# A change to a kernel

A Trainium2 kernel in raw Bass. Each change is traced through the code before it is run; then its result is given, and at the end why.

## The inputs

From the reference program:

~~~python
kernel_name = 'mk_adaln_ffn_d1_seqx_r2_9d275b'
~~~

The reference program's inputs, by name, type and shape:

~~~text
x: float32 [16, 512, 512]
fside_16xSxS_0: float32 [16, 512, 512]
cond_64: float32 [16, 64]
mask_BxS_bk0: bool [16, 512]
L0_cond_g_in: float32 [512]
L0_cond_null_attn_bias: float32 [16]
L0_cond_Wq: float32 [512, 1024]
L0_cond_Wkv: float32 [512, 128]
L0_cond_Wo: float32 [1024, 512]
L0_cond_g_out: float32 [512]
L0_ffn_norm_weight: float32 [512]
L0_ffn_router_weight: float32 [16, 512]
L0_ffn_router_bias: float32 [16]
L0_ffn_fc1_weight: float32 [16, 2048, 512]
L0_ffn_fc1_bias: float32 [16, 2048]
L0_ffn_fc2_weight: float32 [16, 512, 2048]
L0_ffn_fc2_bias: float32 [16, 512]
~~~

## The kernel

This version passes the check below. Parts that the changes do not touch are left out, as marked.

~~~python
from contextlib import ExitStack
import concourse.bass as bass
import concourse.mybir as mybir
from concourse.alu_op_type import AluOpType as ALU
F32 = mybir.dt.float32
F32R = mybir.dt.float32r
BF16 = mybir.dt.bfloat16
I32 = mybir.dt.int32
U32 = mybir.dt.uint32
U8 = mybir.dt.uint8
I16 = mybir.dt.int16
U16 = mybir.dt.uint16
ACT = mybir.ActivationFunctionType
AX_X = mybir.AxisListType.X
P = 128
B, S, D = 16, 512, 512
H, DH = 16, 64
E, F = 16, 2048
N = B * S
NT = N // P
QT = S // P
KD = D // P
KO = H * DH // P
CAP = N // E
CT = CAP // P
# ... lines 26 to 33 left out
DEPTH = 7
# ... lines 35 to 53 left out
    def __init__(self, eng, sem, base=0):
        self.eng, self.sem, self.base, self.n = eng, sem, base, 0
    def inc(self, instruction):
        instruction.then_inc(self.sem, 1)
        self.n += 1
    def wait(self):
        self.eng.wait_ge(self.sem, self.base + self.n)
    def step(self, instruction):
        self.inc(instruction)
        self.wait()
def f32(ap):
    return ap.bitcast(F32)
def spread(ap, shape):
    return ap.unsqueeze(len(ap.shape)).to_broadcast(shape)
def alone(eng, passed):
    eng.sem_inc(passed, 1)
def make_lists(nc, ctx, io, keep):
    with ExitStack() as scope:
        def sb(name, shape, dt=F32):
            return scope.enter_context(nc.sbuf_tensor("lists_" + name, shape, dt))
        def sem(name):
            return ctx.enter_context(nc.semaphore("lists_" + name))
# ... lines 76 to 81 left out
        zero = sb("zero", [P, NT * QT])
        rank_k = sb("rank_k", [P, NT * QT])
        slot = sb("slot", [P, 2])
# ... lines 85 to 92 left out
        begin = sb("begin", [P, NT])
# ... lines 94 to 223 left out
def attend(nc, ctx, io, keep):
    with ExitStack() as scope:
        def sb(name, shape, dt=F32):
            return scope.enter_context(nc.sbuf_tensor("attend_" + name, shape, dt))
        signals = keep["signals"]
        cleared = [s for name in list(ATTEND_SIGNALS)[:CLEARED] for s in signals[name]]
        def sem(name):
            return signals[name][0]
# ... lines 232 to 268 left out
        bank = [scope.enter_context(nc.psum_tensor(f"attend_bank{n}", [P, 512], F32)) for n in range(8)]
# ... lines 270 to 298 left out
        sum_kept, sum_ready, inv_ready, weight_ready, weight_turned, weight_copied = (
            sem(n) for n in ("sum_kept", "sum_ready", "inv_ready", "weight_ready", "weight_turned", "weight_copied"))
# ... lines 301 to 308 left out
        null_in, begun, passed = sem("null_in"), sem("begun"), sem("passed")
        CONSTANTS = 9
        ident, half = keep["ident"], keep["half"]
# ... lines 312 to 1068 left out
def route_and_experts(nc, ctx, io, keep):
    HALF = CAP // 2
    Q = FT // 2
    G = E * Q
    A11, A12, A22, S1, S2, S3, S4 = range(7)
    B11, B22, B21, T1, T3, T2, T4 = range(7)
    RAW_B12, RAW_B11, RAW_B22, RAW_B21 = range(4)
# ... lines 1076 to 1083 left out
    LA, LB = 32, CAP // 32
    WHOLE = 1.5 * 2 ** 23
    SOURCE, WEIGHT, TOKEN = range(3)
    with ExitStack() as scope:
        scope.enter_context(nc.allow_low_precision(reason="counts are whole numbers up to 1024"))
        def sb(name, shape, dt=F32):
            return scope.enter_context(nc.sbuf_tensor("experts_" + name, shape, dt))
        def sem(name):
            return ctx.enter_context(nc.semaphore("experts_" + name))
        def bank(name):
            return scope.enter_context(nc.psum_tensor("experts_" + name, [P, 512], F32))
        w1_raw = sb("w1_raw", [P, 2, 4, 2 * P])
        s_raw = sb("s_raw", [P, 2, 4, 2 * P])
        w1_hi = sb("w1_hi", [P, 2, 7, 2 * P], F32R)
        w1_lo = sb("w1_lo", [P, 2, 7, 2 * P], F32R)
# ... lines 1099 to 1107 left out
        x_hi = sb("x_hi", [P, 2, 7, 2, HALF], F32R)
        x_lo = sb("x_lo", [P, 2, 7, 2, HALF], F32R)
        x_raw = sb("x_raw", [P, 4, 2, HALF])
        b1 = sb("b1_sb", [P, E, FT])
        b1_now = sb("b1_now", [P, FT])
# ... lines 1113 to 1131 stand in the diff
        rows = sb("rows", [P, CT, D])
        y = sb("y_out", [P, CT, D])
        b_a, b_b, b_c = bank("b_a"), bank("b_b"), bank("b_c")
        b_y = [bank(f"b_y{c}") for c in range(CT)]
        b_turn = bank("b_turn")
        halves = [t[:, :, :].rearrange("p a b -> p (a b)")[:, n * W:(n + 1) * W] for t in (rows, y) for n in range(2)]
        halves += [x_raw[:, :, :, :].rearrange("p a k t -> p (a k t)")[:, n * W:(n + 1) * W] for n in range(2)]
        lg, val, zero, rank_e, mirror, key = halves
# ... lines 1140 to 1144 left out
        gate = sb("gate", [P, NT, E])
        rows_lg = lg.rearrange("p (t e) -> p t e", e=E)
# ... lines 1147 to 1153 stand in the diff
        ladder = sb("ladder", [P, 4])
# ... lines 1155 to 1159 left out
        base = sb("base", [P, 1])
# ... lines 1161 to 1163 left out
        same_i, same, before = p1_copy[:, 0:P].bitcast(I32), p1_copy[:, P:2 * P], p5_copy[:, 0:P]
        tile_id = sb("tile_id", [P, NT])
# ... lines 1166 to 1171 stand in the diff
            sem("iota_ready"), sem("same_int"), sem("same_ready"), sem("before_ready"))
# ... lines 1173 to 1176 left out
            sem("gt_ranked"), sem("eq_ranked"), sem("gt_summed"), sem("eq_summed"))
# ... lines 1178 to 1183 stand in the diff
        high = key.bitcast(I16).rearrange("p (w two) -> p w two", two=2)[:, :, 1]
# ... lines 1185 to 1194 left out
        s_done, w1_hi_done, w1_lo_done = sem("s_done"), sem("w1_hi_done"), sem("w1_lo_done")
        w2_hi_done, w2_lo_done = sem("w2_hi_done"), sem("w2_lo_done")
        product_done, copy_done, sum_done = sem("product_done"), sem("copy_done"), sem("sum_done")
        gelu_done, h_hi_done, h_lo_done = sem("gelu_done"), sem("h_hi_done"), sem("h_lo_done")
        fc2_done, y_ready, y_based, y_scaled, y_added = (
            sem("fc2_done"), sem("y_ready"), sem("y_based"), sem("y_scaled"), sem("y_added"))
        hot_step, hot_ready, list_summed, name_ready, list_ready, list_moved = (
            sem("hot_step"), sem("hot_ready"), sem("list_summed"), sem("name_ready"), sem("list_ready"),
            sem("list_moved"))
        meta_in, rows_in, rows_id_ready, next_ready = sem("meta_in"), sem("rows_in"), sem("rows_id_ready"), sem("next_ready")
        ids_ready, weight_ready = sem("ids_ready"), sem("weight_ready")
        x_turned, x_raw_ready, t_ready = sem("x_turned"), sem("x_raw_ready"), sem("t_ready")
        x_hi_ready, x_lo_ready = sem("x_hi_ready"), sem("x_lo_ready")
        passed, x_copied = sem("passed"), sem("x_copied")
        def side_of(tensor, side, blocks):
            return tensor[:, bass.ds(side, 1), blocks, :, :].rearrange("p o b k t -> p (o b k t)")
        with nc.Block() as block:
            @block.sync
            def _(sp):
# ... lines 1214 to 1220 left out
                def load_b2(e):
                    sp.wait_ge(y_based, CT + e * CT)
                    sp.dma_start(b2[:, :], io["b2"][bass.ds(e, 1), :].to_broadcast([P, D])).then_inc(b2_in, 16)
# ... lines 1224 to 1228 left out
                sp.dma_start(io["out"].rearrange("(a n) d -> a (n d)", a=16),
# ... lines 1230 to 1236 stand in the diff
                                 gate[:, :, :].rearrange("p (j l) c -> p l j c", l=L)[:, n, :, :]).then_inc(meta_out, 16)
                sp.wait_ge(w1_lo_done, 4)
# ... lines 1239 to 1261 left out
            def _(pool):
                def weight_sums(turn, g, slot):
                    pool.wait_ge(w1_in[slot], (turn + 1) * 16)
                    if not (isinstance(g, int) and g < 2):
                        pool.wait_ge(w1_lo_done, (g - 1) * 2)
                    alone(pool, passed)
                    a21, a11, a12, a22 = [w1_raw[:, slot, n, :] for n in range(4)]
                    s1, s2, s3, s4 = [s_raw[:, slot, n, :] for n in range(4)]
                    nc.gpsimd.tensor_tensor(s1, a21, a22, ALU.add).then_inc(s_done, 1)
                    nc.gpsimd.tensor_tensor(s3, a11, a21, ALU.subtract).then_inc(s_done, 1)
                    pool.wait_ge(s_done, g * 4 + 1)
                    nc.gpsimd.tensor_tensor(s2, s1, a11, ALU.subtract).then_inc(s_done, 1)
                    pool.wait_ge(s_done, g * 4 + 3)
                    nc.gpsimd.tensor_tensor(s4, a12, s2, ALU.subtract).then_inc(s_done, 1)
# ... lines 1276 to 1280 left out
                def fetch_meta(n):
                    pool.wait_ge(list_moved, (n + 1) * 16)
# ... lines 1283 to 1288 stand in the diff
                def fetch_rows(n):
                    pool.wait_ge(list_moved, (n + 1) * 16)
                    alone(pool, passed)
                    first = isinstance(n, int) and n == 0
                    if not first:
                        pool.wait_ge(x_turned, n * KD)
                        alone(pool, passed)
                    for c in range(CT):
                        pool.indirect_dma_start(rows[:, c, :], None, keep["xn_dram"],
                                                bass.IndirectOffsetOnAxis(ahead[:, SOURCE, c:c + 1], 0))\
# ... lines 1299 to 1308 stand in the diff
                    nc.gpsimd.tensor_copy(ids[:, :], next_ids[:, :]).then_inc(ids_ready, 1)
                    nc.gpsimd.tensor_copy(weight[:, :], next_weight[:, :]).then_inc(weight_ready, 1)
                    pool.wait_ge(weight_ready, n + 1)
# ... lines 1312 to 1319 left out
                pool.iota(same_i, [[1, P]], base=P, channel_multiplier=-1).then_inc(same_int, 1)
                pool.memset(zero, 0.0).then_inc(iota_ready, 1)
                pool.memset(share[:, :], -(CAP + 1.0) / L).then_inc(iota_ready, 1)
                pool.iota(tile_id[:, :], [[1, J], [J, L]], base=0, channel_multiplier=0,
                          allow_small_or_imprecise_dtypes=True).then_inc(iota_ready, 1)
                pool.iota(tile_ids[:, :], [[1, J], [J, L]], base=0, channel_multiplier=0,
# ... lines 1326 to 1334 stand in the diff
                pool.wait_ge(same_ready, 1)
                pool.affine_select(out=before, in_=same, compare_op=ALU.is_gt, fill=0.0, base=0,
# ... lines 1337 to 1352 stand in the diff
                    keep_ids(e + 1)
                    for q in range(3, Q + 2):
                        weight_sums(e * (Q // 2) + (q + 2) // 2, e * Q + (q + 2), q % 2)
# ... lines 1356 to 1369 left out
            def _(act):
# ... lines 1371 to 1373 left out
                def split_w1_sums(g, slot):
                    act.wait_ge(s_done, (g + 1) * 4)
                    nc.scalar.activation(w1_hi[:, slot, 3:7, :], s_raw[:, slot, :, :], ACT.Copy)\
                        .then_inc(w1_hi_done, 1)
                def x_copy(n, k, source):
                    first = RAW_B12 if k < 2 else RAW_B22
                    act.wait_ge(x_turned, n * KD + k + 1)
                    nc.scalar.activation(x_raw[:, first:first + 2, k % 2, :],
                                         source[:, :].rearrange("p (b t) -> p b t", t=HALF), ACT.Copy)\
                        .then_inc(x_raw_ready, 1)
                def split_x_raw(n, side):
                    act.wait_ge(x_raw_ready, (n + 1) * KD)
                    alone(act, passed)
                    nc.scalar.activation(side_of(x_hi, side, slice(B11, T1)),
                                         x_raw[:, RAW_B11:, :, :].rearrange("p b k t -> p (b k t)"), ACT.Copy)\
                        .then_inc(x_hi_ready, 1)
                def split_x_sums(n, side):
                    act.wait_ge(t_ready, (n + 1) * 8)
                    alone(act, passed)
                    nc.scalar.activation(side_of(x_hi, side, slice(T1, T4 + 1)),
                                         y[:, :, :].rearrange("p b n -> p (b n)"), ACT.Copy).then_inc(x_hi_ready, 1)
                def scale_row(n, c):
                    act.wait_ge(weight_ready, n + 1)
                    act.wait_ge(y_based, CT + n * CT + c + 1)
                    nc.scalar.activation(y[:, c, :], y[:, c, :], ACT.Copy, scale=weight[:, c:c + 1]).then_inc(y_scaled, 1)
# ... lines 1399 to 1409 stand in the diff
                        split_w1_sums(g + 1, 1 - slot)
                    act.wait_ge(product_done, g * 7 + 4)
                    nc.scalar.activation(u2_copy[:, :], b_a[:, 0:HALF], ACT.Copy).then_inc(copy_done, 1)
                    for extra in middle:
                        extra()
                    act.wait_ge(w2_in[slot], (turn + 1) * 16)
# ... lines 1416 to 1439 left out
                for n in range(ROUNDS):
# ... lines 1441 to 1444 left out
                    if n == 1:
                        nc.scalar.activation(low, low_bits, ACT.Copy, scale=UNIT).then_inc(low_ready, 1)
                    elif n == 6:
                        act.wait_ge(shifted, 4)
                        nc.scalar.activation(gate[:, :, :], gate[:, :, :], ACT.Exp).then_inc(exp_ready, 1)
                    elif n == 8:
# ... lines 1451 to 1464 stand in the diff
                        middle, end = (), ()
                        if q == 4:
                            middle = (lambda: x_copy(e + 1, 0, b_c),)
                            end = (lambda: x_copy(e + 1, 1, b_turn),)
                        elif q == 5:
                            middle = (lambda: x_copy(e + 1, 2, b_c),)
# ... lines 1471 to 1477 left out
                    period(e + 1, 0, e * Q + Q, e * (Q // 2) + Q // 2,
                           end=tuple(lambda c=c: scale_row(e, c) for c in range(CT)))
                for q in range(1, Q):
                    g = (E - 1) * Q + q
                    period(E - 1, q, g, g // 2, ahead=q < Q - 1)
                for c in range(CT):
# ... lines 1484 to 1514 stand in the diff
                    dve.wait_ge(name_ready, n + 1)
                    if not (isinstance(n, int) and n == 0):
                        dve.wait_ge(list_moved, n * 16)
                    tile, origin = [b_turn[0:LA, f * LB:(f + 1) * LB].rearrange("a (q c) -> a q c", c=CT) for f in range(2)]
                    part = name_f[:, :].rearrange("a (q c) -> a q c", c=CT)
                    for f, left, by, right in ((SOURCE, origin, P, part), (WEIGHT, part, NT, tile), (TOKEN, tile, P, part)):
# ... lines 1521 to 1532 stand in the diff
                def x_sum(out, k, left, right):
                    nc.vector.tensor_tensor(y[:, out - T1, k * HALF:(k + 1) * HALF], left, right, ALU.subtract)\
# ... lines 1535 to 1540 stand in the diff
                def x_others(n, k, source):
                    dve.wait_ge(x_raw_ready, n * KD + k + 3)
                    x_sum(T3, k, source[:, 0:HALF], x_raw[:, RAW_B12, k, :])
                    dve.wait_ge(t_ready, n * 8 + k + 1)
                    x_sum(T2, k, source[:, 0:HALF], sum_at(T1, k))
                    dve.wait_ge(t_ready, n * 8 + 4 + 3 * k)
                    x_sum(T4, k, source[:, HALF:CAP], sum_at(T2, k))
                def base_row(n, c):
                    dve.wait_ge(weight_ready, n + 1)
# ... lines 1550 to 1555 left out
                def period(q, g, ahead=True, middle=(), end=()):
                    slot = q % 2
                    dve.wait_ge(product_done, g * 7 + 3)
                    dve.wait_ge(copy_done, g * 3 + 1)
                    if not (isinstance(g, int) and g == 0):
                        dve.wait_ge(fc2_done, g)
                        dve.wait_ge(h_lo_done, g * 2)
# ... lines 1563 to 1569 stand in the diff
                        .then_inc(sum_done, 1)
                    dve.wait_ge(product_done, g * 7 + 6)
                    nc.vector.tensor_tensor(h[:, 1, HALF:CAP], p5_copy[:, :], b_a[:, 0:HALF], ALU.add)\
                        .then_inc(sum_done, 1)
                    dve.wait_ge(w2_hi_done, g + 1)
                    nc.vector.tensor_tensor(w2_lo[:, slot, :], w2_raw[:, slot, :], f32(w2_hi[:, slot, :]), ALU.subtract)\
                        .then_inc(w2_lo_done, 1)
                    dve.wait_ge(h_hi_done, g * 2 + 1)
                    nc.vector.tensor_tensor(h_lo[:, slot, 0, :], h[:, 0, :], f32(h_hi[:, slot, 0, :]),
                                            ALU.subtract).then_inc(h_lo_done, 1)
                    for extra in middle:
                        extra()
                    dve.wait_ge(h_hi_done, g * 2 + 2)
                    nc.vector.tensor_tensor(h_lo[:, slot, 1, :], h[:, 1, :], f32(h_hi[:, slot, 1, :]),
                                            ALU.subtract).then_inc(h_lo_done, 1)
                    for extra in end:
                        extra()
# ... lines 1587 to 1609 left out
                def sources():
                    dve.wait_ge(iota_ready, 9)
                    soft.inc(nc.vector.tensor_scalar(source[:, :], tile_id[:, :], -1.0, float(NONE), ALU.mult, ALU.add))
                    soft.wait()
                    soft.inc(nc.vector.tensor_tensor(source[:, :].rearrange("p (j l) -> p j l", l=L),
                                                     source[:, :].rearrange("p (j l) -> p j l", l=L),
                                                     keep["unseen"][:, :].rearrange("p (l j) -> p j l", j=J), ALU.mult))
                def from_where():
                    soft.wait()
# ... lines 1619 to 1625 stand in the diff
                def search(r):
# ... lines 1627 to 1657 left out
                step.inc(nc.vector.tensor_copy(ident_r[:, :], keep["ident"][:, :]))
# ... lines 1659 to 1702 left out
                def places(which, a):
                    turned = b_pos[a][:, :].rearrange("p (t e) -> p e t", e=E)
                    return nc.vector.tensor_scalar(place[:, which, tiles(a, 2)], turned[:, which, :],
                                                   CAP - (LB - 1) / 2.0, 1.0 / LB, ALU.add, ALU.mult)
                def digits(which):
                    step.step(nc.vector.tensor_scalar(pos_a[:, which, :], place[:, which, :], WHOLE, -WHOLE, ALU.add, ALU.add))
# ... lines 1709 to 1715 stand in the diff
                    step.inc(places(first, a))
                step.wait()
# ... lines 1718 to 1750 stand in the diff
                        middle, end = (), ()
# ... lines 1752 to 1757 stand in the diff
                            end = (lambda: x_first(e + 1, 1, b_turn),)
                        elif q == 5:
                            middle = (lambda: x_others(e + 1, 0, b_c),)
                            end = (lambda: x_others(e + 1, 1, b_turn),)
# ... lines 1762 to 1767 left out
                    period(0, e * Q + Q, middle=(lambda: base_row(e, 0),),
                           end=tuple(lambda c=c: base_row(e, c) for c in range(1, CT)))
                for q in range(1, Q):
                    period(q, (E - 1) * Q + q, ahead=q < Q - 1)
                for c in range(CT):
                    base_row(E - 1, c)
# ... lines 1774 to 1783 stand in the diff
                    if k == 0:
                        pe.wait_ge(rows_in, n * CT * 16)
                    for i, c in enumerate((2, 3, 0, 1)):
                        last = nc.tensor.transpose(target[:, i * P:(i + 1) * P], rows[:, c, k * P:(k + 1) * P],
                                                   keep["ident"][:, :])
                    last.then_inc(x_turned, 1)
                def product(target, slot, w, side, x, first, last_in):
                    for k in range(2):
                        cols = slice(k * P, (k + 1) * P)
                        left_hi, left_lo = w1_hi[:, slot, w, cols], w1_lo[:, slot, w, cols]
                        right_hi = x_hi[:, bass.ds(side, 1), x, k, :].rearrange("p o t -> p (o t)")
                        right_lo = x_lo[:, bass.ds(side, 1), x, k, :].rearrange("p o t -> p (o t)")
                        for i, (left, right) in enumerate(((left_hi, right_hi), (left_hi, right_lo), (left_lo, right_hi))):
                            last = nc.tensor.matmul(target[:, 0:HALF], left, right, start=first and k == 0 and i == 0,
                                                    stop=last_in and k == 1 and i == 2, skip_group_check=True)
                    last.then_inc(product_done, 1)
# ... lines 1800 to 1817 left out
                def period(e, q, g, side, rows=None, after_c0=None, after_p4=None, turned=None):
                    slot = q % 2
# ... lines 1820 to 1830 stand in the diff
                        turned()
                    product(b_c, slot, A12, side, B21, True, True)
                    if rows is not None:
                        fc2_first(rows[0], rows[1], g - 1)
                    pe.wait_ge(copy_done, g * 3 + 1)
                    product(b_a, slot, S2, side, T2, False, False)
                    if rows is not None:
                        fc2(*rows, 0, 1)
                    if after_c0 is not None:
                        after_c0()
                    pe.wait_ge(copy_done, g * 3 + 2)
                    product(b_b, slot, S4, side, B22, False, True)
                    pe.wait_ge(copy_done, g * 3 + 3)
                    product(b_a, slot, S3, side, T3, False, False)
                    if rows is not None:
                        fc2(*rows, 1, 1)
                        fc2(*rows, 0, 2)
                    pe.wait_ge(sum_done, g * 3 + 3)
                    product(b_a, slot, A22, side, T4, False, True)
                    if after_p4 is not None:
                        after_p4()
                    if rows is not None:
                        fc2(*rows, 1, 2)
                        fc2(*rows, 0, 3)
                        fc2(*rows, 1, 3)
# ... lines 1856 to 1892 left out
                for j in range(J):
                    if j % 4 == 0:
                        pe.wait_ge(flag_ready, j // 4 + 2)
                    last = nc.tensor.matmul(b_pos[j // 4][:, (j % 4) * P:(j % 4 + 1) * P], flag_e[:, j * P:(j + 1) * P],
                                            ident_r, start=False, stop=j % 4 == 3, skip_group_check=True)
                    if j % 4 == 3:
# ... lines 1899 to 1915 stand in the diff
                        after_c0, after_p4, turned = None, None, None
                        if q in (4, 5):
                            after_c0 = lambda: turn_next(e + 1, (q - 4) * 2, e * Q + q)
                            if q == 5:
                                turned = lambda: pe.wait_ge(t_ready, (e + 1) * 8 + 1)
# ... lines 1921 to 1936 left out
        def sb(name, shape, dt=F32):
            return ctx.enter_context(nc.sbuf_tensor(name, shape, dt))
        keep = {
            "ident": sb("ident", [P, P]),
            "logits": sb("logits", [P, NT + 1, E]),
            "unseen": sb("unseen_tiles", [P, NT]),
            "xn_filled": ctx.enter_context(nc.semaphore("xn_filled")),
            "xn_dram": nc.dram_tensor("xn_dram", [(NT + 1) * P, D], F32).ap(),
# ... lines 1945 to 2011 left out
~~~

## The check

Each version is built for the chip and then run in the instruction-level simulator with its race detector on. The run must end, and the outputs must be finite and agree with the reference within bounds. A version can fail by a data race, a semaphore race, a deadlock, NaN or inf, wrong values, a read of memory that it has not written, or a refusal by the build. The simulator fills memory that was never written with NaN and refuses most reads of bytes that still belong to an earlier tile.

## Change 1, to the kernel above

~~~diff
--- before.py
+++ after.py
@@ -1113,19 +1113,21 @@
         b2 = sb("b2_sb", [P, D])
         pos_a = sb("pos_a", [P, EP, NT], BF16)
         pos_b = sb("pos_b", [P, EP, NT], BF16)
-        ids_a = sb("ids_a", [P, LA, NT], BF16)
-        ids_b = sb("ids_b", [P, LB, NT], BF16)
+        ids_a = sb("ids_a", [P, LA], BF16)
+        ids_b = sb("ids_b", [P, LB], BF16)
         tile_ids = sb("tile_ids", [P, NT], BF16)
         from_ids = sb("from_ids", [P, NT], BF16)
         part_id = sb("part_id", [P, 1])
-        hot_a = sb("hot_a", [P, LA, NT], BF16)
-        named = sb("named", [P, 3, LB, NT], BF16)
+        hot_a = sb("hot_a", [P, NT, LA], BF16)
+        named = sb("named", [P, NT, 3, LB], BF16)
         list_i = sb("list_i", [LA, LB // CT, 3, CT], I32)
         name_f = sb("name_f", [LA, LB])
         ahead = sb("ahead", [P, 3, CT], U32)
         next_ids = sb("next_ids", [P, CT], U32)
         ids = sb("ids", [P, CT], U32)
         rows_meta = sb("rows_meta", [P, CT, E])
+        chosen_sum = sb("chosen_sum", [P, CT])
+        none_chosen = sb("none_chosen", [P, CT])
         next_weight = sb("next_weight", [P, CT])
         weight = sb("weight", [P, CT])
         warm = sb("warm", [P, 1])
@@ -1147,7 +1149,6 @@
         place = fine.rearrange("p (e t) -> p e t", t=NT)
         row_max = sb("row_max", [P, NT])
         row_sum = sb("row_sum", [P, NT])
-        none_sum = sb("none_sum", [P, NT])
         count_d = sb("count_d", [P, 4], F32R)
         count_a = sb("count_a", [P, 4], F32R)
         none4 = sb("none4", [P, 4])
@@ -1166,6 +1167,8 @@
         source = sb("source", [P, NT])
         b_val, b_pos = b_y[0:2], b_y[2:4]
         b_met, b_gt, b_eq = b_a, b_b, b_c
+        b_b11, b_b21, b_b12, b_b22 = b_y
+        hot_b = zero.bitcast(BF16)[:, 0:NT * LB].rearrange("p (t b) -> p t b", b=LB)
         lg_ready = sem("lg_ready")
         val_turned, val_ready, key_ready, low_ready = sem("val_turned"), sem("val_ready"), sem("key_ready"), sem("low_ready")
         iota_ready, same_int, same_ready, before_ready = (
@@ -1178,6 +1181,8 @@
         flag_ready, pos_turned, pos_read, meta_ready, meta_out = (
             sem("flag_ready"), sem("pos_turned"), sem("pos_read"), sem("meta_ready"), sem("meta_out"))
         r_step, r_soft = sem("r_step"), sem("r_soft")
+        first_hot, first_from, first_part = sem("first_hot"), sem("first_from"), sem("first_part")
+        first_hi, first_lo, weight_step = sem("first_hi"), sem("first_lo"), sem("weight_step")
         first_rows = [sem(f"first_rows{c}") for c in range(CT)]
         by_row = keep["logits"][:, 0:NT, :].rearrange("p (l j) e -> p j l e", j=J)
         lg_by_row = lg.rearrange("p (j l e) -> p j l e", l=L, e=E)
@@ -1230,7 +1235,7 @@
                              io["x"].rearrange("(a n) d -> a (n d)", a=16)).then_inc(x_copied, 16)
                 sp.wait_ge(w1_lo_done, 2)
                 load_w1(2, 0)
-                sp.wait_ge(meta_ready, 1)
+                sp.wait_ge(meta_ready, 2)
                 sp.wait_ge(x_turned, KD)
                 for n in range(L):
                     sp.dma_start(keep["meta_dram"].rearrange("(p t) c -> p t c", t=NT)[:, n * J:(n + 1) * J, :],
@@ -1283,6 +1288,9 @@
                     alone(pool, passed)
                     if isinstance(n, int) and n == 0:
                         pool.wait_ge(meta_out, 16 * L)
+                    else:
+                        pool.wait_ge(next_ready, 2 * n)
+                        alone(pool, passed)
                     for c in range(CT):
                         pool.indirect_dma_start(rows_meta[:, c, :], None, keep["meta_dram"],
                                                 bass.IndirectOffsetOnAxis(ahead[:, WEIGHT, c:c + 1], 0)).then_inc(meta_in, 16)
@@ -1299,10 +1307,6 @@
                             .then_inc(first_rows[c] if first else rows_in, 16)
                 def keep_ids(n):
                     nc.gpsimd.tensor_copy(next_ids[:, :], ahead[:, TOKEN, :]).then_inc(next_ready, 1)
-                    pool.wait_ge(meta_in, (n + 1) * CT * 16)
-                    alone(pool, passed)
-                    nc.gpsimd.tensor_copy(next_weight[:, :], rows_meta[:, :, bass.ds(n, 1)].rearrange("p c o -> p (c o)"))\
-                        .then_inc(next_ready, 1)
                 def adopt(n):
                     pool.wait_ge(next_ready, 2 * (n + 1))
                     alone(pool, passed)
@@ -1326,9 +1330,9 @@
                           allow_small_or_imprecise_dtypes=True).then_inc(iota_ready, 1)
                 pool.iota(part_id[:, :], [[1, 1]], base=0, channel_multiplier=1,
                           allow_small_or_imprecise_dtypes=True).then_inc(iota_ready, 1)
-                pool.iota(ids_a[:, :, :], [[1, LA], [0, NT]], base=0, channel_multiplier=0,
+                pool.iota(ids_a[:, :], [[1, LA]], base=0, channel_multiplier=0,
                           allow_small_or_imprecise_dtypes=True).then_inc(iota_ready, 1)
-                pool.iota(ids_b[:, :, :], [[2, LB], [0, NT]], base=1 - LB, channel_multiplier=0,
+                pool.iota(ids_b[:, :], [[2, LB]], base=1 - LB, channel_multiplier=0,
                           allow_small_or_imprecise_dtypes=True).then_inc(iota_ready, 1)
                 pool.memset(pos_a[:, E:EP, :], -1.0).then_inc(iota_ready, 1)
                 pool.memset(pos_b[:, E:EP, :], 0.0).then_inc(iota_ready, 1)
@@ -1337,16 +1341,23 @@
                                    pattern=[[1, P]], channel_multiplier=-1).then_inc(before_ready, 1)
                 weight_sums(0, 0, 0)
                 weight_sums(0, 1, 1)
+                for a in range(2):
+                    half = slice(a * NT // 2, (a + 1) * NT // 2)
+                    pool.wait_ge(first_hot, a + 1)
+                    alone(pool, passed)
+                    nc.gpsimd.tensor_tensor(named[:, half, 1, :], hot_b[:, half, :],
+                                            from_ids[:, half].unsqueeze(2).to_broadcast([P, NT // 2, LB]),
+                                            ALU.mult).then_inc(first_from, 1)
                 move_list(0)
                 fetch_rows(0)
+                weight_sums(1, 2, 0)
                 fetch_meta(0)
                 keep_ids(0)
+                weight_sums(1, 3, 1)
+                pool.wait_ge(x_copied, 16)
                 adopt(0)
                 move_list(1)
-                weight_sums(1, 2, 0)
                 fetch_meta(1)
-                pool.wait_ge(x_copied, 16)
-                weight_sums(1, 3, 1)
                 weight_sums(2, 4, 0)
                 with pool.Fori(0, E - 1) as e:
                     fetch_rows(e + 1)
@@ -1399,11 +1410,21 @@
                 def adopt_b1(e):
                     nc.scalar.activation(b1_now[:, :], b1[:, bass.ds(e, 1), :].rearrange("p o f -> p (o f)"), ACT.Copy)\
                         .then_inc(b1_ready, 1)
-                def period(e, q, g, turn, ahead=True, middle=(), end=()):
+                def first_split(out, source):
+                    nc.scalar.activation(side_of(x_hi, 0, slice(out, out + 1)), source, ACT.Copy).then_inc(first_hi, 1)
+                def first_sum_split(out, ready):
+                    act.wait_ge(t_ready, ready)
+                    first_split(out, y[:, out - T1, :])
+                def first_raw(out, source):
+                    nc.scalar.activation(x_raw[:, out, :, :].rearrange("p k t -> p (k t)"), source, ACT.Copy)\
+                        .then_inc(x_raw_ready, 2)
+                def period(e, q, g, turn, ahead=True, begin=(), middle=(), end=()):
                     slot = q % 2
                     act.wait_ge(product_done, g * 7 + 1)
                     nc.scalar.activation(p1_copy[:, :], b_a[:, 0:HALF], ACT.Copy).then_inc(copy_done, 1)
-                    act.wait_ge(product_done, g * 7 + 2)
+                    for extra in begin:
+                        extra()
+                    act.wait_ge(product_done, 3 if isinstance(g, int) and g == 0 else g * 7 + 2)
                     nc.scalar.activation(p5_copy[:, :], b_b[:, 0:HALF], ACT.Copy).then_inc(copy_done, 1)
                     if ahead:
                         split_w1_raw(turn + (1 if q % 2 else 0), 1 - slot)
@@ -1451,14 +1472,27 @@
                         split_w1_raw(0, 0)
                     elif n == 9:
                         split_w1_sums(0, 0)
-                for k in range(KD):
-                    x_copy(0, k, b_y[k])
-                split_x_raw(0, 0)
-                split_x_sums(0, 0)
+                for a in range(2):
+                    half = slice(a * NT // 2, (a + 1) * NT // 2)
+                    act.wait_ge(first_hot, a + 1)
+                    nc.scalar.activation(named[:, half, 2, :], hot_b[:, half, :], ACT.Copy, scale=part_id[:, 0:1])\
+                        .then_inc(first_part, 1)
                 act.wait_ge(b1_in, 16)
                 nc.scalar.activation(warm[:, :], b1[:, 0, 0:1], ACT.Gelu).then_inc(passed, 1)
                 adopt_b1(0)
-                period(0, 0, 0, 0)
+                act.wait_ge(x_turned, 1)
+                first_split(B11, b_b11[:, :])
+                act.wait_ge(x_turned, 2)
+                first_split(B21, b_b21[:, :])
+                first_raw(RAW_B11, b_b11[:, :])
+                act.wait_ge(x_turned, 3)
+                first_raw(RAW_B12, b_b12[:, :])
+                first_sum_split(T1, 2)
+                first_sum_split(T2, 4)
+                def first_b22():
+                    act.wait_ge(x_turned, 4)
+                    first_split(B22, b_b22[:, :])
+                period(0, 0, 0, 0, begin=(first_b22, lambda: first_sum_split(T3, 6), lambda: first_sum_split(T4, 8)))
                 with act.Fori(0, E - 1) as e:
                     side = act.snap((e + 1) % 2)
                     for q in range(1, Q):
@@ -1484,31 +1518,60 @@
                     scale_row(E - 1, c)
             @block.vector
             def _(dve):
-                def split_w1(g, slot):
-                    dve.wait_ge(w1_hi_done, g * 2 + 1)
-                    nc.vector.tensor_tensor(w1_lo[:, slot, 0:3, :], w1_raw[:, slot, 1:4, :], f32(w1_hi[:, slot, 0:3, :]),
-                                            ALU.subtract).then_inc(w1_lo_done, 1)
-                    dve.wait_ge(w1_hi_done, g * 2 + 2)
-                    nc.vector.tensor_tensor(w1_lo[:, slot, 3:7, :], s_raw[:, slot, :, :], f32(w1_hi[:, slot, 3:7, :]), ALU.subtract).then_inc(w1_lo_done, 1)
+                def split_w1(g, slot, part):
+                    dve.wait_ge(w1_hi_done, g * 2 + part + 1)
+                    of, source = ((slice(0, 3), w1_raw[:, slot, 1:4, :]), (slice(3, 7), s_raw[:, slot, :, :]))[part]
+                    nc.vector.tensor_tensor(w1_lo[:, slot, of, :], source, f32(w1_hi[:, slot, of, :]), ALU.subtract)\
+                        .then_inc(w1_lo_done, 1)
+                def digit(of, n, tiles, times):
+                    return of[:, bass.ds(n, 1), tiles].rearrange("p o t -> p t o")\
+                        .to_broadcast([P, tiles.stop - tiles.start, times])
                 def hot(n, part):
                     if part == 0:
-                        if not (isinstance(n, int) and n == 0):
-                            dve.wait_ge(list_summed, n)
-                        nc.vector.tensor_tensor(hot_a[:, :, :], pos_a[:, bass.ds(n, 1), :].to_broadcast([P, LA, NT]),
-                                                ids_a[:, :, :], ALU.is_equal).then_inc(hot_step, 1)
+                        dve.wait_ge(list_summed, n)
+                        nc.vector.tensor_tensor(hot_a[:, :, :], digit(pos_a, n, slice(0, NT), LA),
+                                                ids_a[:, :].unsqueeze(1).to_broadcast([P, NT, LA]),
+                                                ALU.is_equal).then_inc(hot_step, 1)
                     elif part == 1:
-                        nc.vector.tensor_tensor(named[:, 2, :, :], pos_b[:, bass.ds(n, 1), :].to_broadcast([P, LB, NT]),
-                                                ids_b[:, :, :], ALU.is_equal).then_inc(hot_step, 1)
+                        nc.vector.tensor_tensor(named[:, :, 2, :], digit(pos_b, n, slice(0, NT), LB),
+                                                ids_b[:, :].unsqueeze(1).to_broadcast([P, NT, LB]),
+                                                ALU.is_equal).then_inc(hot_step, 1)
                     elif part == 2:
-                        dve.wait_ge(hot_step, n * 4 + 2)
+                        dve.wait_ge(hot_step, (n - 1) * 4 + 2)
                         for f, numbers in ((0, tile_ids), (1, from_ids)):
-                            nc.vector.tensor_tensor(named[:, f, :, :], named[:, 2, :, :],
-                                                    numbers[:, :].unsqueeze(1).to_broadcast([P, LB, NT]),
+                            nc.vector.tensor_tensor(named[:, :, f, :], named[:, :, 2, :],
+                                                    numbers[:, :].unsqueeze(2).to_broadcast([P, NT, LB]),
                                                     ALU.mult).then_inc(hot_step, 1)
                     else:
-                        dve.wait_ge(hot_step, n * 4 + 4)
-                        nc.vector.tensor_scalar(named[:, 2, :, :], named[:, 2, :, :], part_id[:, :], None,
+                        dve.wait_ge(hot_step, (n - 1) * 4 + 4)
+                        nc.vector.tensor_scalar(named[:, :, 2, :], named[:, :, 2, :], part_id[:, :], None,
                                                 ALU.mult).then_inc(hot_ready, 1)
+                def first_list(a):
+                    half = slice(a * NT // 2, (a + 1) * NT // 2)
+                    nc.vector.tensor_tensor(hot_b[:, half, :], digit(pos_b, 0, half, LB),
+                                            ids_b[:, :].unsqueeze(1).to_broadcast([P, NT // 2, LB]),
+                                            ALU.is_equal).then_inc(first_hot, 1)
+                    nc.vector.tensor_tensor(hot_a[:, half, :], digit(pos_a, 0, half, LA),
+                                            ids_a[:, :].unsqueeze(1).to_broadcast([P, NT // 2, LA]),
+                                            ALU.is_equal).then_inc(hot_ready, 1)
+                    dve.wait_ge(first_hot, a + 1)
+                    nc.vector.tensor_tensor(named[:, half, 0, :], hot_b[:, half, :],
+                                            tile_ids[:, half].unsqueeze(2).to_broadcast([P, NT // 2, LB]),
+                                            ALU.mult).then_inc(hot_ready, 1)
+                def weigh(n):
+                    dve.wait_ge(meta_in, (n + 1) * CT * 16)
+                    nc.vector.tensor_reduce(chosen_sum[:, :], rows_meta[:, :, :], AX_X, ALU.add).then_inc(weight_step, 1)
+                    dve.wait_ge(weight_step, n * 4 + 1)
+                    nc.vector.tensor_scalar(none_chosen[:, :], chosen_sum[:, :], 0.0, None, ALU.is_equal).then_inc(weight_step, 1)
+                    dve.wait_ge(weight_step, n * 4 + 2)
+                    nc.vector.tensor_tensor(chosen_sum[:, :], chosen_sum[:, :], none_chosen[:, :], ALU.add).then_inc(weight_step, 1)
+                    dve.wait_ge(weight_step, n * 4 + 3)
+                    nc.vector.reciprocal(chosen_sum[:, :], chosen_sum[:, :]).then_inc(weight_step, 1)
+                    dve.wait_ge(weight_step, n * 4 + 4)
+                    if not (isinstance(n, int) and n == 0):
+                        dve.wait_ge(weight_ready, n)
+                    nc.vector.tensor_tensor(next_weight[:, :], rows_meta[:, :, bass.ds(n, 1)].rearrange("p c o -> p (c o)"),
+                                            chosen_sum[:, :], ALU.mult).then_inc(next_ready, 1)
                 def name(n):
                     dve.wait_ge(list_summed, n + 1)
                     nc.vector.tensor_copy(name_f[:, :], b_turn[0:LA, 2 * LB:3 * LB]).then_inc(name_ready, 1)
@@ -1521,12 +1584,12 @@
                         nc.vector.scalar_tensor_tensor(list_i[:, :, f, :], left, float(by), right, ALU.mult, ALU.add)\
                             .then_inc(list_ready, 1)
                 def split_x_raw(n, side):
-                    dve.wait_ge(x_hi_ready, n * 2 + 1)
+                    dve.wait_ge(x_hi_ready, (n - 1) * 2 + 1)
                     nc.vector.tensor_tensor(side_of(x_lo, side, slice(B11, T1)),
                                             x_raw[:, RAW_B11:, :, :].rearrange("p b k t -> p (b k t)"),
                                             f32(side_of(x_hi, side, slice(B11, T1))), ALU.subtract).then_inc(x_lo_ready, 1)
                 def split_x_sums(n, side):
-                    dve.wait_ge(x_hi_ready, n * 2 + 2)
+                    dve.wait_ge(x_hi_ready, (n - 1) * 2 + 2)
                     nc.vector.tensor_tensor(side_of(x_lo, side, slice(T1, T4 + 1)),
                                             y[:, :, :].rearrange("p b n -> p (b n)"),
                                             f32(side_of(x_hi, side, slice(T1, T4 + 1))), ALU.subtract).then_inc(x_lo_ready, 1)
@@ -1535,6 +1598,12 @@
                         .then_inc(t_ready, 1)
                 def sum_at(n, k):
                     return y[:, n - T1, k * HALF:(k + 1) * HALF]
+                def first_sum(out, left, right):
+                    nc.vector.tensor_tensor(y[:, out - T1, :], left, right, ALU.subtract).then_inc(t_ready, 2)
+                def first_low(out, source, ready):
+                    dve.wait_ge(first_hi, ready)
+                    nc.vector.tensor_tensor(side_of(x_lo, 0, slice(out, out + 1)), source,
+                                            f32(side_of(x_hi, 0, slice(out, out + 1))), ALU.subtract).then_inc(first_lo, 1)
                 def x_first(n, k, source):
                     dve.wait_ge(x_raw_ready, n * KD + k + 1)
                     x_sum(T1, k, source[:, 0:HALF], x_raw[:, RAW_B11, k, :])
@@ -1563,7 +1632,8 @@
                     nc.vector.tensor_tensor(h[:, 0, 0:HALF], p1_copy[:, :], b_c[:, 0:HALF], ALU.add)\
                         .then_inc(sum_done, 1)
                     if ahead:
-                        split_w1(g + 1, 1 - slot)
+                        for part in range(2):
+                            split_w1(g + 1, 1 - slot, part)
                     dve.wait_ge(product_done, g * 7 + 5)
                     dve.wait_ge(copy_done, g * 3 + 3)
                     nc.vector.tensor_tensor(h[:, 0, HALF:CAP], u2_copy[:, :], b_b[:, 0:HALF], ALU.add)\
@@ -1619,7 +1689,7 @@
                     soft.inc(nc.vector.tensor_tensor(from_ids[:, :], source[:, :], tile_id[:, :], ALU.add))
                 def shares():
                     dve.wait_ge(iota_ready, 9)
-                    soft.inc(nc.vector.tensor_scalar(ids_b[:, :, :], ids_b[:, :, :], 1.0 / (2 * LB), None, ALU.mult))
+                    soft.inc(nc.vector.tensor_scalar(ids_b[:, :], ids_b[:, :], 1.0 / (2 * LB), None, ALU.mult))
                 beside = {0: (highest, 0), 1: (highest, 1), 2: (shift, 0), 3: (shift, 1), 4: (shift, 2), 5: (shift, 3), 6: (sources,), 7: (from_where,),
                           8: (total, 0), 9: (total, 1), 10: (invert,), 11: (normalise, 0), 12: (normalise, 1),
                           13: (normalise, 2), 14: (normalise, 3), 15: (shares,)}
@@ -1709,7 +1779,7 @@
                     step.step(nc.vector.tensor_tensor(pos_b[:, which, :], place[:, which, :], pos_a[:, which, :], ALU.subtract))
                 def chosen(a):
                     held = gate[:, tiles(a, 2), :].rearrange("p t e -> p (t e)")
-                    step.inc(nc.vector.scalar_tensor_tensor(held, b_pos[a][:, :], 0.0, held, ALU.is_lt, ALU.mult))
+                    nc.vector.scalar_tensor_tensor(held, b_pos[a][:, :], 0.0, held, ALU.is_lt, ALU.mult).then_inc(meta_ready, 1)
                 first, others = slice(0, 1), slice(1, E)
                 for a in range(2):
                     dve.wait_ge(pos_turned, a + 1)
@@ -1718,33 +1788,44 @@
                 soft.wait()
                 digits(first)
                 dve.sem_inc(y_based, CT)
-                for part in range(4):
-                    hot(0, part)
-                split_w1(0, 0)
+                for a in range(2):
+                    first_list(a)
+                split_w1(0, 0, 0)
                 name(0)
                 for a in range(2):
                     step.inc(places(others, a))
                 for a in range(2):
                     chosen(a)
                 step.wait()
+                dve.wait_ge(meta_ready, 2)
                 dve.sem_inc(pos_read, 1)
                 digits(others)
-                for part in range(4):
-                    hot(1, part)
-                step.step(nc.vector.tensor_reduce(row_sum[:, :], gate[:, :, :], AX_X, ALU.add))
-                step.step(nc.vector.tensor_scalar(none_sum[:, :], row_sum[:, :], 0.0, None, ALU.is_equal))
-                step.step(nc.vector.tensor_tensor(row_sum[:, :], row_sum[:, :], none_sum[:, :], ALU.add))
-                step.step(nc.vector.reciprocal(row_sum[:, :], row_sum[:, :]))
-                nc.vector.tensor_tensor(gate[:, :, :], gate[:, :, :], spread(row_sum[:, :], [P, NT, E]), ALU.mult)\
-                    .then_inc(meta_ready, 1)
+                split_w1(0, 0, 1)
+                hot(1, 0)
+                hot(1, 1)
+                first_low(B11, b_b11[:, :], 1)
+                first_low(B21, b_b21[:, :], 2)
+                dve.wait_ge(x_turned, 3)
+                dve.wait_ge(x_raw_ready, 2)
+                first_sum(T1, b_b12[:, :], x_raw[:, RAW_B11, :, :].rearrange("p k t -> p (k t)"))
+                dve.wait_ge(x_turned, 4)
+                dve.wait_ge(t_ready, 2)
+                first_sum(T2, b_b22[:, :], y[:, T1 - T1, :])
+                first_low(T1, y[:, T1 - T1, :], 3)
+                dve.wait_ge(x_raw_ready, 4)
+                first_sum(T3, b_b22[:, :], x_raw[:, RAW_B12, :, :].rearrange("p k t -> p (k t)"))
+                dve.wait_ge(t_ready, 4)
+                first_sum(T4, b_b21[:, :], y[:, T2 - T1, :])
+                first_low(T2, y[:, T2 - T1, :], 4)
+                first_low(B22, b_b22[:, :], 5)
+                first_low(T3, y[:, T3 - T1, :], 6)
+                first_low(T4, y[:, T4 - T1, :], 7)
+                dve.sem_inc(y_based, CT)
+                period(0, 0)
+                hot(1, 2)
+                hot(1, 3)
+                weigh(0)
                 name(1)
-                for k in range(2):
-                    x_first(0, k, b_y[k])
-                for k in range(2):
-                    x_others(0, k, b_y[2 + k])
-                split_x_raw(0, 0)
-                split_x_sums(0, 0)
-                period(0, 0)
                 with dve.Fori(0, E - 1) as e:
                     side = dve.snap((e + 1) % 2)
                     for q in range(1, Q):
@@ -1752,6 +1833,7 @@
                         if q == 2:
                             end = (lambda: hot(e + 2, 0), lambda: hot(e + 2, 1))
                         elif q == 3:
+                            middle = (lambda: weigh(e + 1),)
                             end = (lambda: hot(e + 2, 2), lambda: hot(e + 2, 3))
                         elif q == 4:
                             middle = (lambda: x_first(e + 1, 0, b_c),)
@@ -1774,10 +1856,17 @@
             @block.tensor
             def _(pe):
                 def make_list(n):
-                    pe.wait_ge(hot_ready, n + 1)
+                    first = isinstance(n, int) and n == 0
+                    if not first:
+                        pe.wait_ge(hot_ready, 4 + n)
                     for t in range(NT):
-                        last = nc.tensor.matmul(b_turn[0:LA, 0:3 * LB], hot_a[:, :, t],
-                                                named[:, :, :, t].rearrange("p f b -> p (f b)"),
+                        if first and t % (NT // 2) == 0:
+                            half = t // (NT // 2) + 1
+                            pe.wait_ge(hot_ready, 2 * half)
+                            pe.wait_ge(first_from, half)
+                            pe.wait_ge(first_part, half)
+                        last = nc.tensor.matmul(b_turn[0:LA, 0:3 * LB], hot_a[:, t, :],
+                                                named[:, t, :, :].rearrange("p f b -> p (f b)"),
                                                 start=(t == 0), stop=(t == NT - 1))
                     last.then_inc(list_summed, 1)
                 def turn(n, k, target):
@@ -1820,11 +1909,11 @@
                     if rows is not None:
                         pe.wait_ge(gelu_done, g * 3)
                     if q == 0:
-                        pe.wait_ge(x_lo_ready, e * 2 + 1)
+                        pe.wait_ge(x_lo_ready, (e - 1) * 2 + 1)
                     pe.wait_ge(w1_lo_done, g * 2 + 1)
                     product(b_a, slot, A11, side, B11, True, False)
                     if q == 0:
-                        pe.wait_ge(x_lo_ready, e * 2 + 2)
+                        pe.wait_ge(x_lo_ready, (e - 1) * 2 + 2)
                     pe.wait_ge(w1_lo_done, g * 2 + 2)
                     product(b_b, slot, S1, side, T1, True, False)
                     if turned is not None:
@@ -1899,17 +1988,38 @@
                         last.then_inc(pos_turned, 1)
                 pe.sem_inc(fc2_done, 1)
                 make_list(0)
+                for c in range(CT):
+                    if c == 2:
+                        pe.wait_ge(pos_read, 1)
+                    pe.wait_ge(first_rows[c], 16)
+                    for k in range(KD):
+                        target = ((b_b11, b_b21), (b_b12, b_b22))[c // 2][k // 2]
+                        at = (k % 2) * HALF + (c % 2) * P
+                        last = nc.tensor.transpose(target[:, at:at + P], rows[:, c, k * P:(k + 1) * P], keep["ident"][:, :])
+                        if c % 2 == 1 and k % 2 == 1:
+                            last.then_inc(x_turned, 1)
+                pe.wait_ge(w1_lo_done, 1)
+                pe.wait_ge(first_lo, 1)
+                product(b_a, 0, A11, 0, B11, True, False)
+                pe.wait_ge(first_lo, 2)
+                product(b_c, 0, A12, 0, B21, True, True)
+                pe.wait_ge(w1_lo_done, 2)
+                pe.wait_ge(first_lo, 3)
+                product(b_b, 0, S1, 0, T1, True, False)
+                pe.wait_ge(copy_done, 1)
+                pe.wait_ge(first_lo, 4)
+                product(b_a, 0, S2, 0, T2, False, False)
+                pe.wait_ge(copy_done, 2)
+                pe.wait_ge(first_lo, 5)
+                product(b_b, 0, S4, 0, B22, False, True)
+                pe.wait_ge(copy_done, 3)
+                pe.wait_ge(first_lo, 6)
+                product(b_a, 0, S3, 0, T3, False, False)
+                pe.wait_ge(sum_done, 3)
+                pe.wait_ge(first_lo, 7)
+                product(b_a, 0, A22, 0, T4, False, True)
                 pe.wait_ge(list_ready, 3)
                 make_list(1)
-                pe.wait_ge(pos_read, 1)
-                for i, c in enumerate((0, 1, 2, 3)):
-                    pe.wait_ge(first_rows[c], 16)
-                    for k in range(KD):
-                        last = nc.tensor.transpose(b_y[k][:, (c + 2) % 4 * P:((c + 2) % 4 + 1) * P],
-                                                   rows[:, c, k * P:(k + 1) * P], keep["ident"][:, :])
-                        if c == CT - 1:
-                            last.then_inc(x_turned, 1)
-                period(0, 0, 0, 0)
                 with pe.Fori(0, E - 1) as e:
                     side = pe.snap(e % 2)
                     for q in range(1, Q):
~~~

### Trace

1. Hunks in order.
- Buffers: `ids_a`/`ids_b` become 2-D, `hot_a`/`named` become tile-major, `chosen_sum`/`none_chosen` are added and `none_sum` is removed.
- Aliases: `b_b11, b_b21, b_b12, b_b22 = b_y`, and `hot_b` over `zero`. Six semaphores are added.
- SP: `meta_ready` is awaited at 2.
- Pool: `fetch_meta` waits `next_ready`, `keep_ids` loses the weight copy, `first_from` products are added, and the start is reordered.
- ACT: `first_split`, `first_raw`, `first_sum_split`, `first_part`, and `begin` hooks.
- DVE: `split_w1` in parts, `hot` re-laid, `first_list`, `weigh`, `first_sum`, `first_low`, `chosen` on `meta_ready`, a second `dve.sem_inc(y_based, CT)`, and `period(0, 0)` moved.
- PE: `make_list` waits, `x_lo_ready` offsets, transposes by c, and an inlined first period.

2. Shapes. CAP = 8192/16 = 512, CT = 4, NT = 64, LB = 16, LA = 32, HALF = 256. `hot_a` keeps 2048 elements and `named` keeps 64·3·16 = 3072. `ids_a` and `ids_b` shrink; the two new [P, 4] tensors add 32 bytes, against 256 saved on `none_sum`. `digit` turns [P,1,n] into [P,n,1], broadcast to [P,n,times], which matches `hot_a[:, half, :]`. Pool touches only SBUF in its new multiply. Space and operands close.

3. Does `hot_b` collide with T1? `zero` is the first 1024 words of `y`; `hot_b` takes 1024 bf16, or 512 words, which is exactly `y[:,0,:]`, the home of T1. Its readers are DVE itself, Pool (`first_from`) and ACT (`first_part`). `first_sum(T1, …)` runs after `dve.wait_ge(x_turned, 3)`. PE raises that after `make_list(0)`, which waited `first_from` 2 and `first_part` 2. The readers are therefore done. The last readers of `zero` during the search are left out.

4. List counts. `first_list` gives `hot_ready` 2 per half, so 4; `hot(1, 3)` makes 5, and `make_list(1)` waits 4 + 1 = 5. For n = 2 the wait is 6. `hot(1, …)` waits `hot_step` at 2 and then 4, now counting from round 1. `hot(1,0)` waits `list_summed` 1 before overwriting `hot_a`. Consistent.

5. Meta and weights. `chosen` gives `meta_ready` 2, and SP waits 2 plus `x_turned` 4. PE increments at (c=1, k=1), (1,3), (3,1), (3,3), so 4 in all. `weigh(0)` waits `meta_in` 64 and steps through 1..4. `next_ready` gets one from Pool and one from DVE per round. `adopt(0)` waits 2, and only `keep_ids(0)` and `weigh(0)` can have fired, since `fetch_meta(1)` stands later in Pool's queue. `fetch_meta(1)` waits 2, which protects `rows_meta`. `weigh(1)` waits `weight_ready` 1 before rewriting `next_weight`. In the middle, `adopt(e+1)` needs 2(e+2), again one pair per round. The ownership of these bytes holds.

6. Can the start deadlock? Pool waits `first_hot` 1 and 2, both raised early by DVE. DVE `name(0)` waits `list_summed` 1, which PE gives after both halves. Pool's `weight_sums(1, 2, 0)` needs `w1_lo_done` 2 from `split_w1(0, 0, 1)`, which depends on nothing later from Pool. DVE `first_low(B22, …, 5)` needs ACT's `first_b22`, which follows `product_done` 1; PE needs only `first_lo` 1 for that. T3 and T4 need `t_ready` 6 and 8, which DVE raises before waiting `first_hi` 5. `x_raw_ready` reaches 2+2 = 4 = KD and `t_ready` reaches 8, so the later round bases agree. ACT waits `product_done` 3 for `b_b`, and S1 is indeed third. No cycle appears in the printed lines.

7. Who reads a PSUM bank beside whom? ACT issues `first_split(B11, b_b11)`, `first_split(B21, b_b21)`, then `first_raw(RAW_B11, b_b11[:, :])`. DVE issues `first_low(B11, b_b11[:, :], 1)` after `first_hi` ≥ 1 only. Nothing orders ACT's second read of `b_b11` against DVE's read of it. Likewise, after `x_turned` 4, ACT runs `first_split(B22, b_b22)` while DVE runs `first_sum(T2, b_b22[:, :], …)`; neither waits for the other. The Trainium skill's page on PSUM says that two engines on one bank and quadrant at once collide, reads against reads included. This is an overlap possible in time; whether the simulator reports two reads is not shown.

8. Is the extra `y_based` bump harmless? The passing code has one `dve.sem_inc(y_based, CT)` after `digits(first)`, and that line stays. The change adds a second before `period(0, 0)`. So `y_based` is 8, not 4, before any `base_row`. The printed consumers are unchanged: `act.wait_ge(y_based, CT + n * CT + c + 1)` and `sp.wait_ge(y_based, CT + e * CT)`. The waits fit one increment per `base_row` on top of one CT; the increment itself is in left-out lines.

9. Follow n = 0. `scale_row(0, c)` waits 5, 6, 7, 8 for c = 0..3. All are met by the second bump, before `base_row(0, 0)`. Its other wait, `weight_ready` 1, comes from `adopt(0)`, also earlier. ACT then reads and writes `y[:, c, :]` in the period that follows fc2 of expert 0. DVE's `base_row(0, c)` for c = 1..3 is issued at the end of its own `period(0, e * Q + Q, …)`, after `h_lo` work, with no wait on ACT's scale. Two engines access `y[:, c, :]`, and the only semaphore between them is satisfied early. The same holds in a middle round: n = 7 waits 4+28+c+1, reached one whole round ahead. In the last, `scale_row(15, c)` waits 69..72, when the count is already 72 after `base_row(14, 3)`.

10. The same offset hits `b2`. `load_b2(1)` waits 8, met before `base_row(0, 0)` reads expert 0's `b2`. That wait then no longer orders the DMA write of `b2` after that read. Where SP calls it is left out, but the printed wait no longer protects the read.

11. Remaining: `place` is written by `places(others, a)` and read by `digits(others)`. Formerly the transposes came after `make_list(1)`, and so after those digits; now they come before it. If `fine` lies in `x_raw` or `x_hi`, ACT's early writes would touch it. The line that places `fine` is left out, so nothing is concluded.

12. Weighing. Build limits, deadlock and round counts look sound. The doubled `y_based` increment removes the ordering between `base_row` and `scale_row` in every round. That is certain on any schedule for a detector that follows ordering. The unordered ACT/DVE use of `b_b11` and `b_b22` comes earlier in time and is of the same class. Wrong values would follow, but the race should be reported first. The forecast is a data race.

Verdict before the run: it fails with a data race (chance of passing: 6 in 100).

### Result

The version failed with a data race.

~~~text
PsumBankConflict: PSUM bank conflict (core 0): DVE READ(experts_b_y0) and the earlier Activation READ(experts_b_y0) both use PSUM bank 3, partitions 0-31, and nothing orders them: the earlier instruction is Activation instruction #719 and engine DVE is only synchronized with Activation instructions through #717.
Prior Instruction I-8009 : ACT Activation out=[dt.float32@experts_x_raw_set+512:[[2048, 128], [1, 512]]] in=[dt.float32@experts_b_y0_set:[[512, 128], [1, 512]], 0, 1, 0] func=ActivationFunctionType.Copy  update:S[experts_x_raw_ready]+=2
Current Instruction I-8952 : DVE TensorTensor wait:S[experts_first_hi]>=1 out=[dt.float32r@experts_x_lo_set:[[7168, 128], [1, 512]]] in=[dt.float32@experts_b_y0_set:[[512, 128], [1, 512]], dt.float32@experts_x_hi_set:[[7168, 128], [1, 512]]] op=AluOpType.subtract  update:S[experts_first_lo]++1
~~~

## Trying a fix

Step 7 found it: Activation #719 is `first_raw(RAW_B11, ...)`, unordered with DVE's `first_low(B11, ...)`, which `first_hi` 1 synchronizes only through #717, on `experts_b_y0`, bank 3. The repair must order shared reads of `b_b11`, `b_b12`, `b_b22`, and drop step 8's duplicate `y_based` increment.

~~~diff
--- before.py
+++ after.py
@@ -1482,8 +1482,8 @@
                 adopt_b1(0)
                 act.wait_ge(x_turned, 1)
+                first_raw(RAW_B11, b_b11[:, :])
                 first_split(B11, b_b11[:, :])
                 act.wait_ge(x_turned, 2)
                 first_split(B21, b_b21[:, :])
-                first_raw(RAW_B11, b_b11[:, :])
                 act.wait_ge(x_turned, 3)
                 first_raw(RAW_B12, b_b12[:, :])
@@ -1492,4 +1492,5 @@
                 def first_b22():
                     act.wait_ge(x_turned, 4)
+                    act.wait_ge(t_ready, 6)
                     first_split(B22, b_b22[:, :])
                 period(0, 0, 0, 0, begin=(first_b22, lambda: first_sum_split(T3, 6), lambda: first_sum_split(T4, 8)))
@@ -1807,5 +1808,5 @@
                 first_low(B21, b_b21[:, :], 2)
                 dve.wait_ge(x_turned, 3)
-                dve.wait_ge(x_raw_ready, 2)
+                dve.wait_ge(x_raw_ready, 4)
                 first_sum(T1, b_b12[:, :], x_raw[:, RAW_B11, :, :].rearrange("p k t -> p (k t)"))
                 dve.wait_ge(x_turned, 4)
@@ -1821,5 +1822,4 @@
                 first_low(T3, y[:, T3 - T1, :], 6)
                 first_low(T4, y[:, T4 - T1, :], 7)
-                dve.sem_inc(y_based, CT)
                 period(0, 0)
                 hot(1, 2)
~~~

`first_hi` 1 now follows both ACT reads of `b_b11`; `x_raw_ready` 4 covers `b_b12`; `t_ready` 6 puts ACT's `b_b22` read after DVE's T2 and T3 sums, and `first_hi` 5 orders the last read. ACT has already given `first_hi` 4 and `x_raw_ready` 4, so no cycle arises. One `y_based` bump restores the counts. The left-out home of `fine` and other hidden overlaps remain the main risk. Chance of passing: 73 in 100.

The patched version passed the check.

The run confirms that the four edits together pass in the simulator; the patched version was not run on a chip. The patch orders the conflicting ACT and DVE reads of `b_b11`, `b_b12` and `b_b22`; the missing order of those reads is the fault itself. No run tested any hunk alone. "One `y_based` bump restores the counts" rests on left-out lines: the increment in `base_row` is not printed. The home of `fine` stays unknown.

## Why change 1 failed

What decides is that a wait for a count covers only the instructions up to the one that raised it. An engine that reads a bank again afterwards, where nothing else orders that read, is unordered with the waiter. Before the change ACT read each `b_y` bank once for the first expert's transposed rows, in `x_copy`, and DVE's `x_first` and `x_others` waited for that copy's own `x_raw_ready` count. The rule for reads comes from the message and from the Trainium skill's PSUM page. That page measured a ScalarE read against a VectorE read of one bank and quadrant on trn2: a collision error and mostly wrong data when they overlap. A chip would be harmed whenever timing lets the two reads overlap.

The trace in hindsight. The forecast was right. Step 7 named the exact pair, and its doubt whether two reads are reported is settled. Step 12 rested the forecast first on the doubled `y_based` increment, which the message does not report, and named the bank reads second.

- Step 7, "neither waits for the other": false for T2. ACT passes `first_sum_split(T2, 4)` before `first_b22`, and DVE's T2 raises `t_ready` to 4. The unordered `b_b22` pair is `first_b22` with `first_sum(T3, ...)`. The `b_b12` pair, `first_raw` beside `first_sum(T1, ...)`, was missed.
- Step 9, "waits 69..72": 65..68, and by the step's own count the value after `base_row(14, 3)` is 68, not 72.
- Step 6, "PE needs only `first_lo` 1": it also waits `w1_lo_done` 1.

No run tested the doubled `y_based` of steps 8 to 10 by itself; the patched version drops the later increment. The "certain" of step 12 is too strong, since those steps lean on left-out lines, as does step 11.

To carry over. When two engines use one PSUM bank and quadrant, list every access of each to it, and check that each pair of accesses from different engines is ordered one way or the other, reads against reads included. Where a wait is to give that order, its count must cover the other engine's last access that has to come first.
